# A change to a kernel

A Trainium2 kernel in raw Bass. Each change is traced through the code before it is run; then its result is given, and at the end why.

## The kernel

This version passes the check below. Parts that the changes do not touch are left out, as marked.

~~~python
from contextlib import ExitStack
import numpy as np
import concourse.bass as bass
from concourse import mybir
F32 = mybir.dt.float32
F32R = mybir.dt.float32r
BF16 = mybir.dt.bfloat16
I32 = mybir.dt.int32
ALU = mybir.AluOpType
ACT = mybir.ActivationFunctionType
AXX = mybir.AxisListType.X
P = 128
# ... lines 13 to 19 stand in the diff
class Turn:
    def __init__(self, value, least=None):
        self.value = value
        self.fixed = least is None
# ... lines 24 to 29 stand in the diff
    least = turn.least * per + more
    if turn.fixed and least <= 0:
        return
    assert least > 0
    eng.wait_ge(sem, turn.count(per, more))
class Chain:
    def __init__(self, eng, sem, per):
        self.eng, self.sem, self.per = eng, sem, per
    def begin(self, turn, done=0):
        self.turn, self.n = turn, done
    def link(self, instruction):
        self.n += 1
        instruction.then_inc(self.sem, 1)
        wait(self.eng, self.sem, self.turn, self.per, self.n)
    def end(self):
        assert self.n == self.per, (self.n, self.per)
def build(nc, x_in, w_qkva, gamma_in, router_in, w0_in, w1_in, wo_in, out):
    G, S, D = x_in.shape
    E, _, H = w0_in.shape
    CAP = (2 * S // E + 3) // 4 * 4
    KD = D // P
    TILES = S // P
    HT = TILES // 2
    T = HT * P
    NCH = 3 * D // P
    HC = -(-H // P)
    HLAST = H - (HC - 1) * P
    ROW = D + 4
    GT1, GT2, EX1, TOK = D, D + 1, D + 2, D + 3
    ESLOTS = G * CAP
    NSLOT = E * ESLOTS
# ... lines 61 to 63 left out
    WCOL = 2 * KD * P + D
    STAGES = 4
# ... lines 66 to 68 left out
    slots = nc.dram_tensor("slots", [NSLOT + 2 * S, ROW], F32, kind="Internal").ap()
    sums = nc.dram_tensor("sums", [NTOK + T, D], F32, kind="Internal").ap()
    with ExitStack() as ctx:
        def sb(name, shape, dt=F32):
            return ctx.enter_context(nc.sbuf_tensor(name, shape, dt))
        def sem(name):
            return ctx.enter_context(nc.semaphore(name))
# ... lines 76 to 84 stand in the diff
        wTlo = sb("wTlo", [P, KD, 3 * D], F32R)
        sig = sb("sig", [P, KD, T])
        y = sb("y", [P, 2, KD, T])
        z = sb("z", [P, 2, KD, T])
        x2nT = sb("x2nT", [P, KD, T])
        fill = sb("fill", [P, FJ, ROW])
        whi = sb("whi", [P, HC, WCOL], F32R)
        wlo = sb("wlo", [P, HC, WCOL], F32R)
        stage = sb("stage", [P, STAGES, WCOL])
        hhi = sb("hhi", [P, 3, T], F32R)
        hlo = sb("hlo", [P, 3, T], F32R)
        ident = sb("ident", [P, P])
        before = sb("before", [P, P], BF16)
# ... lines 98 to 105 left out
        tokid = sb("tokid", [P, TILES])
# ... lines 107 to 120 left out
        mx = sb("mx", [P, TILES])
        dl = sb("dl", [P, TILES, E])
# ... lines 123 to 125 left out
        raw = sb("raw", [P, TILES, E])
        eq = sb("eq", [P, TILES, E])
        gate = sb("gate", [P, 2, TILES])
        top = sb("top", [P, 2, TILES])
        mask = sb("mask", [P, 2, TILES, E], BF16)
        cnt1 = sb("cnt1", [P, E])
        pos = sb("pos", [P, 2, TILES, E])
# ... lines 133 to 142 stand in the diff
        hf = y[:, 0]
        bank = [ctx.enter_context(nc.psum_tensor(f"bank{i}", [P, 512], F32)) for i in range(8)]
        tA = bank[0:2]
# ... lines 146 to 153 stand in the diff
        consts_loaded = sem("consts_loaded")
        wq_loaded = sem("wq_loaded")
        consts_made = sem("consts_made")
# ... lines 157 to 168 left out
        place_chain = sem("place_chain")
# ... lines 170 to 176 left out
        split_lo = sem("split_lo")
        a_done = sem("a_done")
        kv_done = sem("kv_done")
        q_done = sem("q_done")
        sig_done = sem("sig_done")
        scan_done = sem("scan_done")
        z_done = sem("z_done")
        back = sem("back")
        x1_done = sem("x1_done")
        stats2 = sem("stats2")
# ... lines 187 to 193 stand in the diff
        logits = sem("logits")
        shifted = sem("shifted")
        exps = sem("exps")
        masks = sem("masks")
        counted = sem("counted")
        routed = sem("routed")
        scattered = sem("scattered")
        scatter_done = sem("scatter_done")
        w_staged = [sem(f"w_staged{i}") for i in range(STAGES)]
        w_hi0 = sem("w_hi0")
        w_split0 = sem("w_split0")
# ... lines 205 to 221 left out
        apart = {eng: sem(f"apart{i}") for i, eng in enumerate((nc.sync, nc.vector, nc.gpsimd))}
        out_stored = sem("out_stored")
        block = ctx.enter_context(nc.Block())
        def stand_apart(eng):
            eng.sem_inc(apart[eng], 1)
        def xslot(g, h, j, n=1):
# ... lines 228 to 238 stand in the diff
        def experts(eng, fn):
            with eng.Fori(0, E - 1) as e:
                fn(Turn(e, 0), False)
            fn(Turn(E - 1), True)
        def weight_loads(sync, e, hc):
            n = P if hc < HC - 1 else HLAST
            c = slice(hc * P, hc * P + n)
            s = hc % STAGES
            ev = e.value
            for k, w in enumerate((w0_in, w1_in)):
                src = w[bass.ds(ev, 1), :, c].rearrange("o (k p) h -> p (o k) h", p=P)
                dst = stage[:, s, k * KD * P:(k + 1) * KD * P].rearrange("p (k h) -> p k h", k=KD)[:, :, 0:n]
                sync.dma_start(dst, src).then_inc(w_staged[s], 16)
# ... lines 252 to 257 stand in the diff
        def chunk_before(hc):
            return hc - STAGES if hc >= STAGES else max(c for c in range(HC) if c % STAGES == hc) - HC
        @block.sync
        def _(sync):
            def wait_apart(signal, turn, per, more):
                wait(sync, signal, turn, per, more)
                if not turn.fixed:
# ... lines 265 to 268 left out
            def load_x(g, h):
                if not g.fixed or g.value >= XSLOTS:
                    wait_apart(x1_stored[h], g, 16, -16 * (XSLOTS - 1))
                    wait_apart(norm2, g, 2, -2 * XSLOTS + h + 1)
# ... lines 273 to 286 left out
            sync.dma_start(wraw, w_qkva.rearrange("(c p) d -> p c d", p=P)).then_inc(wq_loaded, 16)
# ... lines 288 to 296 left out
            sync.dma_start(sums[NTOK:NTOK + T, :].rearrange("(p j) c -> p j c", p=P),
                           fill[:, :, 0:D]).then_inc(sums_tail, 16)
            for n in range(E * FT):
                sync.dma_start(slots[n * T:(n + 1) * T, :].rearrange("(p j) c -> p j c", p=P),
                               fill[:, :, :]).then_inc(prefilled, 16)
                if n == FT:
                    load_x(Turn(2), 0)
                    load_x(Turn(2), 1)
            def step(i):
                for h in range(2):
                    if not i.fixed or i.value < G + 1:
# ... lines 308 to 317 stand in the diff
                step(Turn(i))
            def load_rows(e, t):
                wait_apart(rows_free, e, FT, t + 1)
                sync.wait_ge(scatter_done, 2 * (t + 1) + FREE_SCATTER)
                src = slots[0:NSLOT, :].rearrange("(e s) c -> e s c", e=E)[bass.ds(e.value, 1), t * T:(t + 1) * T, :]
# ... lines 323 to 327 left out
            sync.wait_ge(norm2, 2 * (last_there + 1))
            load_rows(Turn(0), 0)
            sync.wait_ge(w_split0, HC)
            def expert(e, last):
                for t in range(FT):
                    if t < FT - 1:
                        load_rows(e, t + 1)
                    elif not last:
                        load_rows(e.plus(1), 0)
                        for hc in range(HC):
                            wait_apart(w_split, e, HC, HC + chunk_before(hc) + 1)
# ... lines 339 to 347 left out
        def _(pool):
            pool.sem_inc(scatter_done, FREE_SCATTER)
            pool.sem_inc(rows_free, FREE_ROWS)
            pool.memset(ident[:, :], 0.0).then_inc(consts_raw, 1)
# ... lines 352 to 361 left out
            pool.iota(fill[:, :, TOK].bitcast(I32), pattern=[[1, FJ]], base=NTOK,
                      channel_multiplier=FJ).then_inc(fill_made, 1)
            pool.iota(rank[:, :], pattern=[[-1, E]], base=E, channel_multiplier=0,
                      allow_small_or_imprecise_dtypes=True)
            pool.iota(dump[:, :], pattern=[[P, 2 * TILES]], base=NSLOT, channel_multiplier=1,
                      allow_small_or_imprecise_dtypes=True)
            pool.iota(tokid[:, :], pattern=[[P, TILES]], base=0, channel_multiplier=1,
# ... lines 369 to 381 stand in the diff
                pool.tensor_tensor(pw1[:, h, 1, :], ve1[:, h, 1, :], phalf[:, :], ALU.pow).then_inc(pow1, 1)
            def powers2(g, h):
                wait(pool, stats2, g, 2, h + 1)
                pool.tensor_tensor(sc2[:, h, :], ve2[:, h, :], nhalf[:, :], ALU.pow).then_inc(pow2, 1)
            def scatter(g, k, a, b):
# ... lines 387 to 417 stand in the diff
                pool.wait_ge(x1_stored[h], 16 * G)
            def expert(e, last):
                for t in range(FT):
                    wait(pool, y_read, e, FT * FJ, FJ * (t + 1) + FJ)
                    stand_apart(pool)
                    for j in range(FJ):
                        idx = rows2[:, t % 2, j, TOK:TOK + 1].bitcast(I32)
                        pool.indirect_dma_start(sums[:, :], bass.IndirectOffsetOnAxis(idx, 0),
                                                ysb[:, t % 2, j, :], None, compute_op=ALU.add).then_inc(added, 16)
# ... lines 427 to 430 left out
        def _(act):
            act.sem_inc(y_read, FJ)
            act.wait_ge(consts_loaded, 32)
            def sigmoid(g, h, ch):
                wait(act, a_done, g, 4, 2 * h + ch + 1)
                act.activation(sig[:, ch, :], pa[:, :], ACT.Sigmoid).then_inc(sig_done, 1)
            def normalise1(g, h):
                wait(act, fac1, g, 2, h + 1)
                wait(act, t1, g, 2, h)
                for j in range(HT):
                    last = act.activation(xn[:, j, :], xslot(g, h, j), ACT.Identity,
                                          bias=nb1[:, h, j:j + 1], scale=sc1[:, h, j:j + 1])
                last.then_inc(norm1, 1)
            def split1(g, h):
                wait(act, t1, g, 2, h + 1)
                for k in range(KD):
                    act.activation(xThi[:, h, k, :], tA[k][:, :], ACT.Copy, scale=gamma[:, k:k + 1]).then_inc(split_hi, 1)
# ... lines 448 to 463 stand in the diff
                for k in range(KD):
                    act.activation(x2nT[:, k, :], tC[k][:, :], ACT.Copy).then_inc(x2nT_done, 1)
            def exponent(g):
                wait(act, shifted, g, 1, 1)
                act.activation(ex[:, :, :], dl[:, :, :], ACT.Exp).then_inc(exps, 1)
            act.wait_ge(wq_t, 1)
# ... lines 470 to 503 stand in the diff
                    wait(act, ft, e, KD * FT, KD * t + k + 1)
                    act.activation(xThi[:, t % 2, k, :], tA[k][:, :], ACT.Copy).then_inc(fx_hi, 1)
            prepare(Turn(0), 0)
            for h in range(2):
                act.wait_ge(x1_stored[h], 16 * G)
            def next_weights(e, hc):
                staged(act, e.plus(1), hc)
                wait(act, down, e, HC * FT, HC * (FT - 1) + hc + 1 + FREE_DOWN)
                act.activation(whi[:, hc, :], stage[:, hc % STAGES, :], ACT.Copy).then_inc(w_hi, 1)
            def expert(e, last):
                for t in range(FT):
                    fetch = t == FT - 1 and not last
                    for hc in range(HC):
# ... lines 517 to 524 left out
                        act.activation(hhi[0:n, hc % 3, :], hf[0:n, hc % 2, :], ACT.Copy).then_inc(h_hi, 1)
# ... lines 526 to 540 left out
        def _(dve):
# ... lines 542 to 548 left out
            in_choose = Chain(dve, choose_chain, 14)
            in_place = Chain(dve, place_chain, 9)
            in_gate = Chain(dve, gate_chain, FT + 1)
            def statistics1(g, h):
                wait(dve, x_loaded[h], g, 16, 16)
                stand_apart(dve)
                in_stats1.begin(g, 2 * h)
                for j in range(HT):
                    last = dve.bn_stats(st1[:, h, j, :], xslot(g, h, j))
                in_stats1.link(last)
                stand_apart(dve)
                for j in range(HT):
                    last = dve.bn_aggr(mv1[:, h, j, :], st1[:, h, j, :])
                in_stats1.link(last)
                dve.tensor_scalar(ve1[:, h, 0, :], mv1[:, h, :, 1], LN_EPS, None, ALU.add)
                dve.tensor_scalar(ve1[:, h, 1, :], mv1[:, h, :, 1], float(D), None, ALU.mult).then_inc(stats1, 1)
            def factors1(g, h):
                wait(dve, pow1, g, 2, h + 1)
                in_fac1.begin(g, 4 * h)
                in_fac1.link(dve.tensor_tensor(nrm[:, :], pw1[:, h, 0, :], pw1[:, h, 1, :], ALU.mult))
                in_fac1.link(dve.tensor_scalar(rec[:, :], nrm[:, :], NORM_MIN, None, ALU.max))
                in_fac1.link(dve.reciprocal(rec[:, :], rec[:, :]))
                in_fac1.link(dve.scalar_tensor_tensor(out=sc1[:, h, :], in0=pw1[:, h, 0, :], scalar=float(D) ** 0.5,
                                                      in1=rec[:, :], op0=ALU.mult, op1=ALU.mult))
                dve.scalar_tensor_tensor(out=nb1[:, h, :], in0=mv1[:, h, :, 0], scalar=-1.0, in1=sc1[:, h, :],
                                         op0=ALU.mult, op1=ALU.mult).then_inc(fac1, 1)
            def split1(g, h):
                for k in range(KD):
                    wait(dve, split_hi, g, 4, 2 * h + k + 1)
                    dve.scalar_tensor_tensor(out=xTlo[:, h, k, :], in0=tA[k][:, :], scalar=gamma[:, k:k + 1],
                                             in1=xThi[:, h, k, :].bitcast(F32), op0=ALU.mult,
                                             op1=ALU.subtract).then_inc(split_lo, 1)
            def recurrence(g, h, ch):
                n = 2 * h + ch + 1
                wait(dve, sig_done, g, 4, n)
                wait(dve, kv_done, g, 4, n)
                dve.tensor_tensor_scan(y[:, h, ch, :], sig[:, ch, :], pkv[:, :],
                                       0.0 if h == 0 else y[:, 0, ch, T - 1:T], ALU.mult, ALU.add).then_inc(scan_done, 1)
                wait(dve, scan_done, g, 4, n)
                wait(dve, q_done, g, 4, n)
                wait(dve, back, g, 2, h - 1)
                dve.tensor_tensor(z[:, h, ch, :], pq[:, :], y[:, h, ch, :], ALU.mult).then_inc(z_done, 1)
            def residual(g, h):
                wait(dve, back, g, 2, h + 1)
                for m in range(HT // 2):
                    at = xslot(g, h, 2 * m, 2)
                    last = dve.tensor_tensor(at, at, tC[m][:, :], ALU.add)
                last.then_inc(x1_done, 1)
                wait(dve, x1_done, g, 2, h + 1)
                stand_apart(dve)
                in_stats2.begin(g, 2 * h)
                for j in range(HT):
                    last = dve.bn_stats(st2[:, h, j, :], xslot(g, h, j))
                in_stats2.link(last)
                stand_apart(dve)
                for j in range(HT):
                    last = dve.bn_aggr(mv2[:, h, j, :], st2[:, h, j, :])
                in_stats2.link(last)
                dve.tensor_scalar(ve2[:, h, :], mv2[:, h, :, 1], LN_EPS, None, ALU.add).then_inc(stats2, 1)
            def factors2(g, h):
                wait(dve, pow2, g, 2, h + 1)
                dve.scalar_tensor_tensor(out=nb2[:, h, :], in0=mv2[:, h, :, 0], scalar=-1.0, in1=sc2[:, h, :],
                                         op0=ALU.mult, op1=ALU.mult).then_inc(fac2, 1)
            def over_experts(ap):
                return ap.unsqueeze(2).to_broadcast([P, TILES, E])
# ... lines 614 to 626 stand in the diff
                for k in range(2):
                    p = raw if k == 0 else ex
                    link(dve.reduce_max(gate[:, k, :], p[:, :, :], AXX))
                    link(dve.tensor_tensor(eq[:, :, :], p[:, :, :], over_experts(gate[:, k, :]), ALU.is_equal))
                    link(dve.tensor_tensor(dl[:, :, :], eq[:, :, :], ranks, ALU.mult))
                    link(dve.reduce_max(top[:, k, :], dl[:, :, :], AXX))
                    ins = dve.tensor_tensor(mask[:, k, :, :], dl[:, :, :], over_experts(top[:, k, :]), ALU.is_equal)
                    if k == 0:
                        link(ins)
                        link(dve.scalar_tensor_tensor(
                            out=ex[:, :, :].rearrange("p t e -> p (t e)"),
                            in0=mask[:, 0, :, :].rearrange("p t e -> p (t e)"), scalar=0.0,
                            in1=raw[:, :, :].rearrange("p t e -> p (t e)"), op0=ALU.is_equal, op1=ALU.mult))
                    else:
                        ins.then_inc(masks, 1)
                in_choose.end()
            def place(g):
                wait(dve, counted, g, 1, 1)
                in_place.begin(g)
                link = in_place.link
                link(dve.tensor_scalar(cnt1[:, :], tot, float(CAP), None, ALU.min))
                dve.tensor_tensor(pos[:, 0, :, :], cum4[:, 0], mask[:, 0, :, :], ALU.mult)
                link(dve.tensor_tensor(pos[:, 1, :, :], cum4[:, 1],
                                       cnt1[:, :].unsqueeze(1).to_broadcast([P, TILES, E]), ALU.add))
# ... lines 651 to 658 stand in the diff
                                              op0=ALU.mult, op1=ALU.add))
                link(dve.scalar_tensor_tensor(out=slotf2, in0=slotf2, scalar=slotbase[:, :], in1=dump[:, :],
# ... lines 661 to 671 stand in the diff
                in_place.end()
            for k in range(KD):
                for m, (a, b) in enumerate(((0, 512), (512, NCH * P))):
                    dve.wait_ge(wq_hi, 2 * k + m + 1)
# ... lines 676 to 712 stand in the diff
                wait(dve, rows_loaded[p], e, 16 * FT // 2, 16 * (t // 2 + 1))
                dve.scalar_tensor_tensor(out=gsel[:, 0, :], in0=rows2[:, p, :, EX1], scalar=expert_no[:, :],
                                         in1=rows2[:, p, :, GT1], op0=ALU.is_equal, op1=ALU.mult)
                in_gate.begin(e, t)
                in_gate.link(dve.scalar_tensor_tensor(out=gsel[:, 1, :], in0=rows2[:, p, :, EX1],
                                                      scalar=expert_no[:, :], in1=rows2[:, p, :, GT2],
                                                      op0=ALU.not_equal, op1=ALU.mult))
                dve.tensor_tensor(gslot[:, p, :], gsel[:, 0, :], gsel[:, 1, :], ALU.add).then_inc(gate_done, 1)
                for k in range(KD):
                    wait(dve, fx_hi, e, KD * FT, KD * t + k + 1)
                    dve.tensor_tensor(xTlo[:, p, k, :], tA[k][:, :], xThi[:, p, k, :].bitcast(F32),
                                      ALU.subtract).then_inc(fx_lo, 1)
            prepare(Turn(0), 0)
            def next_weights(e, hc):
                wait(dve, w_hi, e, HC, hc + 1)
                dve.tensor_tensor(wlo[:, hc, :], stage[:, hc % STAGES, :], whi[:, hc, :].bitcast(F32),
                                  ALU.subtract).then_inc(w_split, 1)
            def expert(e, last):
                for t in range(FT):
                    fetch = t == FT - 1 and not last
                    for hc in range(HC):
# ... lines 734 to 737 left out
                        dve.tensor_tensor(hf[0:n, hc % 2, :], up[hc % 2][1][0:n, :], gel[0:n, hc % 2, :],
                                          ALU.mult).then_inc(mul_done, 1)
                        wait(dve, h_hi, e, HC * FT, c + 1)
                        dve.tensor_tensor(hlo[0:n, hc % 3, :], hf[0:n, hc % 2, :], hhi[0:n, hc % 3, :].bitcast(F32),
                                          ALU.subtract).then_inc(h_lo, 1)
# ... lines 743 to 755 left out
        def _(pe):
# ... lines 757 to 759 left out
            PARTS = ((0, 0), (0, 1), (1, 0))
            def projection(g, h, ch):
# ... lines 762 to 771 stand in the diff
                            last = pe.matmul(dst[:, :], (wThi, wTlo)[wp][:, k, cols], (xThi, xTlo)[xp][:, h, k, :],
                                             start=m == 0 and k == 0, stop=m == 2 and k == KD - 1)
                    last.then_inc(done, 1)
# ... lines 775 to 780 stand in the diff
                last.then_inc(t1, 1)
            def transpose_back(g, h):
                wait(pe, z_done, g, 4, 2 * h + 2)
                if h == 0:
                    wait(pe, x2nT_done, g, 4, 0)
                else:
                    wait(pe, x1_done, g, 2, 1)
                for j in range(HT):
                    for k in range(KD):
                        at = (j % 2) * D + k * P
                        last = pe.transpose(tC[j // 2][:, at:at + P], z[:, h, k, j * P:(j + 1) * P], ident[:, :])
                last.then_inc(back, 1)
            def transpose2(g, h):
                wait(pe, norm2, g, 2, h + 1)
                if h == 0:
                    wait(pe, x1_done, g, 2, 2)
                else:
# ... lines 798 to 804 stand in the diff
                if h == 0:
                    wait(pe, shifted, g, 1, 0)
                for j in range(HT):
                    for k in range(KD):
                        at = (h * HT + j) * E
                        last = pe.matmul(lg[:, at:at + E], x2nT[:, k, j * P:(j + 1) * P], router[:, k, :],
                                         start=k == 0, stop=k == KD - 1)
# ... lines 812 to 817 stand in the diff
                    for u in range(t):
                        pe.matmul(cum4[:, :, t, :], ones[:, :], mask[:, :, u, :], start=False, stop=u == t - 1)
                for t in range(TILES):
                    last = pe.matmul(tot, ones[:, :], mask[:, 0, t, :], start=t == 0, stop=t == TILES - 1)
                last.then_inc(counted, 1)
            pe.wait_ge(wq_loaded, 16)
            for k in range(KD):
                for c in range(NCH):
                    last = pe.transpose(bank[2 * k + c // 4][:, (c % 4) * P:(c % 4 + 1) * P],
                                        wraw[:, c, k * P:(k + 1) * P], ident[:, :])
            last.then_inc(wq_t, 1)
# ... lines 829 to 858 stand in the diff
                wait(pe, rows_loaded[p], e, 16 * FT // 2, 16 * (t // 2 + 1))
                for k in range(KD):
# ... lines 861 to 866 stand in the diff
            pe.wait_ge(x2nT_done, 4 * G)
            def up_chunk(e, t, hc):
# ... lines 869 to 876 left out
                for w, done in ((0, up0), (1, up1)):
                    for m, (wp, xp) in enumerate(PARTS):
                        for k in range(KD):
                            at = (w * KD + k) * P
                            last = pe.matmul(up[hc % 2][w][0:n, :], (whi, wlo)[wp][:, hc, at:at + n],
                                             (xThi, xTlo)[xp][:, t % 2, k, :],
                                             start=m == 0 and k == 0, stop=m == 2 and k == KD - 1)
                    last.then_inc(done, 1)
            def down_chunk(e, t, hc):
                n = P if hc < HC - 1 else HLAST
# ... lines 887 to 893 stand in the diff
                                         (hhi, hlo)[xp][0:n, hc % 3, j * P:(j + 1) * P],
                                         (whi, wlo)[wp][0:n, hc, 2 * KD * P:WCOL],
# ... lines 896 to 927 left out
~~~

## The check

Each version is built for the chip and then run in the instruction-level simulator with its race detector on. The run must end, and the outputs must be finite and agree with the reference within bounds. A version can fail by a data race, a semaphore race, a deadlock, NaN or inf, wrong values, a read of memory that it has not written, or a refusal by the build. The simulator fills memory that was never written with NaN and refuses most reads of bytes that still belong to an earlier tile.

## Change 1, to the kernel above

~~~diff
--- before.py
+++ after.py
@@ -13,7 +13,7 @@
 PREPARE = 6
 LN_EPS = 1e-5
 NORM_MIN = 1e-12
-FREE_SCATTER = 1
+FREE_SCATTER = 2
 FREE_MUL = 2
 FREE_DOWN = 3
 FREE_ROWS = 2
@@ -24,6 +24,9 @@
         self.least = value if least is None else least
     def plus(self, n):
         return Turn(self.value + n, None if self.fixed else self.least + n)
+    @property
+    def parity(self):
+        return self.least % 2
     def count(self, per, more):
         return self.value * per + more
 def wait(eng, sem, turn, per, more):
@@ -76,9 +79,8 @@
         ROWS2 = 2 * FJ * ROW
         xring = sb("xring", [P, 2 * XG + ROWS2])
         assert ROWS2 >= XG
-        rows = sb("rows", [P, TILES, ROW])
+        rows = sb("rows", [P, 2, TILES, ROW])
         xn = sb("xn", [P, HT, D])
-        x2n = sb("x2n", [P, 2, HT, D])
         xThi = sb("xThi", [P, 2, KD, T], F32R)
         xTlo = sb("xTlo", [P, 2, KD, T], F32R)
         wThi = sb("wThi", [P, KD, 3 * D], F32R)
@@ -133,10 +135,10 @@
         psel = sb("psel", [P, 2, TILES])
         keep = sb("keep", [P, 2, TILES])
         slotf = sb("slotf", [P, 2, TILES])
-        sloti = sb("sloti", [P, 2, TILES], I32)
+        sloti = sb("sloti", [P, 2, 2, TILES], I32)
         gsel = sb("gsel", [P, 2, FJ])
         gslot = sb("gslot", [P, 2, FJ])
-        wraw = x2n[:, :, :, :].rearrange("p a b c -> p (a b c)")[:, 0:NCH * D].rearrange("p (c d) -> p c d", c=NCH)
+        wraw = rows[:, 0].rearrange("p j c -> p (j c)")[:, 0:NCH * D].rearrange("p (c d) -> p c d", c=NCH)
         rows2 = xring[:, 2 * XG:2 * XG + ROWS2].rearrange("p (b j c) -> p b j c", b=2, j=FJ)
         ysb = xring[:, 0:2 * FJ * D].rearrange("p (b j c) -> p b j c", b=2, j=FJ)
         gel = sig
@@ -146,8 +148,8 @@
         pa, pkv, pq = bank[2], bank[3], bank[4]
         tC = bank[5:7]
         lg = bank[7][:, 0:TILES * E]
-        cum = bank[7][:, 128:128 + 2 * TILES * E]
-        tot = bank[7][:, 384:384 + E]
+        cum = tA[1][:, 0:2 * TILES * E]
+        tot = tA[1][:, 256:256 + E]
         up = [bank[2:4], bank[5:7]]
         yb = [bank[4], bank[7]]
         x_loaded = [sem(f"x_loaded{h}") for h in range(2)]
@@ -187,7 +189,6 @@
         pow2 = sem("pow2")
         fac2 = sem("fac2")
         norm2 = sem("norm2")
-        rows_x = sem("rows_x")
         x1_stored = [sem(f"x1_stored{h}") for h in range(2)]
         t2 = sem("t2")
         x2nT_done = sem("x2nT_done")
@@ -228,11 +229,12 @@
             at = (g.value % XSLOTS) * XG + (h * HT + j) * D
             return xring[:, bass.ds(at, n * D)]
         def pipeline(eng, stage_fn):
-            for i in range(-1, 2):
+            for i in range(-2, 2):
                 stage_fn(Turn(i))
-            with eng.Fori(2, G - 1) as i:
+            with eng.Fori(2, G - 2, 2) as i:
                 stage_fn(Turn(i, 2))
-            for i in range(G - 1, G + 2):
+                stage_fn(Turn(i + 1, 3))
+            for i in range(G - 2, G + 2):
                 stage_fn(Turn(i))
         def live(i, ahead):
             return True if not i.fixed else 0 <= i.value + ahead < G
@@ -252,6 +254,7 @@
             sync.dma_start(stage[0:n, s, 2 * KD * P:WCOL],
                            wo_in[bass.ds(ev, 1), c, :].rearrange("o h m -> h (o m)")).then_inc(w_staged[s], 16)
         per_stage = [len(range(s, HC, STAGES)) for s in range(STAGES)]
+        first_chunks = {-1: range(0, 2), 0: range(2, 6), 1: range(6, HC)}
         def staged(eng, e, hc):
             s = hc % STAGES
             wait(eng, w_staged[s], e, 48 * per_stage[s], 48 * (hc // STAGES + 1))
@@ -308,10 +311,13 @@
                         store_x1(i.plus(-1), h)
                     if not i.fixed or i.value + 2 < G:
                         load_x(i.plus(2), h)
+            def first_weights(a, b):
+                for hc in range(a, b):
+                    sync.wait_ge(w_split0, chunk_before(hc) + 1)
+                    weight_loads(sync, Turn(0), hc)
+            first_weights(STAGES, 2 * STAGES)
             step(Turn(1))
-            for hc in range(STAGES, HC):
-                sync.wait_ge(w_split0, chunk_before(hc) + 1)
-                weight_loads(sync, Turn(0), hc)
+            first_weights(2 * STAGES, HC)
             with sync.Fori(2, G - 2) as i:
                 step(Turn(i, 2))
             for i in range(G - 2, G + 1):
@@ -369,13 +375,10 @@
                       allow_small_or_imprecise_dtypes=True)
             pool.memset(slotbase[:, :], float(E * ESLOTS))
             pool.memset(expert_no[:, :], 0.0).then_inc(consts_made, 1)
-            def first_weights(a, b):
-                for hc in range(a, b):
-                    staged(pool, Turn(0), hc)
-                    pool.tensor_copy(whi[:, hc, :], stage[:, hc % STAGES, :]).then_inc(w_hi0, 1)
-                    pool.wait_ge(w_hi0, hc + 1)
-                    pool.tensor_tensor(wlo[:, hc, :], stage[:, hc % STAGES, :], whi[:, hc, :].bitcast(F32),
-                                       ALU.subtract).then_inc(w_split0, 1)
+            def first_weights(hc):
+                pool.wait_ge(w_hi0, hc + 1)
+                pool.tensor_tensor(wlo[:, hc, :], stage[:, hc % STAGES, :], whi[:, hc, :].bitcast(F32),
+                                   ALU.subtract).then_inc(w_split0, 1)
             def powers1(g, h):
                 wait(pool, stats1, g, 2, h + 1)
                 pool.tensor_tensor(pw1[:, h, 0, :], ve1[:, h, 0, :], nhalf[:, :], ALU.pow)
@@ -387,31 +390,35 @@
                 if k == 0 and a == 0:
                     pool.wait_ge(prefilled, 16 * E * FT)
                     wait(pool, routed, g, 1, 1)
-                    wait(pool, rows_x, g, 1, 1)
+                    wait(pool, norm2, g, 2, 2)
+                    stand_apart(pool)
                 for t in range(a, b):
-                    pool.indirect_dma_start(slots[:, :], bass.IndirectOffsetOnAxis(sloti[:, k, t:t + 1], 0),
-                                            rows[:, t, :], None).then_inc(scattered, 16)
+                    pool.indirect_dma_start(slots[:, :], bass.IndirectOffsetOnAxis(sloti[:, g.parity, k, t:t + 1], 0),
+                                            rows[:, g.parity, t, :], None).then_inc(scattered, 16)
                 if k == 1 and b == TILES:
                     wait(pool, scattered, g, 16 * 2 * TILES, 16 * 2 * TILES)
                     pool.sem_inc(scatter_done, 1)
             def step(i):
-                A, C, Dg = live(i, 1), live(i, -1), live(i, -2)
-                if A:
-                    powers1(i.plus(1), 0)
-                if C:
-                    powers2(i.plus(-1), 0)
+                S, B, Dg = live(i, 2), live(i, 0), live(i, -2)
+                first = first_chunks.get(i.value, ()) if i.fixed else ()
+                if S:
+                    powers1(i.plus(2), 0)
+                for hc in first[0:len(first) // 2]:
+                    first_weights(hc)
                 if Dg:
-                    scatter(i.plus(-2), 0, 0, TILES // 2)
-                if C:
-                    powers2(i.plus(-1), 1)
+                    scatter(i.plus(-2), 0, 0, TILES)
+                if S:
+                    powers1(i.plus(2), 1)
+                for hc in first[len(first) // 2:]:
+                    first_weights(hc)
+                if B:
+                    powers2(i, 0)
                 if Dg:
-                    scatter(i.plus(-2), 0, TILES // 2, TILES)
-                if A:
-                    powers1(i.plus(1), 1)
+                    scatter(i.plus(-2), 1, 0, TILES // 2)
+                if B:
+                    powers2(i, 1)
                 if Dg:
-                    scatter(i.plus(-2), 1, 0, TILES)
-                if i.fixed and i.value in (0, 1):
-                    first_weights(*((0, STAGES) if i.value == 0 else (STAGES, HC)))
+                    scatter(i.plus(-2), 1, TILES // 2, TILES)
             pipeline(pool, step)
             pool.wait_ge(sums_tail, 16)
             for h in range(2):
@@ -448,16 +455,11 @@
             def normalise2(g, h):
                 wait(act, fac2, g, 2, h + 1)
                 wait(act, t2, g, 2, h - 1)
-                wait(act, rows_x, g, 1, 0)
+                wait(act, scatter_done, g, 1, FREE_SCATTER - 1)
                 for j in range(HT):
-                    last = act.activation(x2n[:, h, j, :], xslot(g, h, j), ACT.Identity,
+                    last = act.activation(rows[:, g.parity, h * HT + j, 0:D], xslot(g, h, j), ACT.Identity,
                                           bias=nb2[:, h, j:j + 1], scale=sc2[:, h, j:j + 1])
                 last.then_inc(norm2, 1)
-            def copy_rows(g):
-                wait(act, scatter_done, g, 1, FREE_SCATTER)
-                wait(act, norm2, g, 2, 2)
-                act.activation(rows[:, :, 0:D], x2n[:, :, :, :].rearrange("p h j c -> p (h j) c"),
-                               ACT.Copy).then_inc(rows_x, 1)
             def read_t2(g, h):
                 wait(act, t2, g, 2, h + 1)
                 wait(act, logits, g, 2, h)
@@ -470,34 +472,42 @@
             for k in range(KD):
                 for a, b in ((0, 512), (512, NCH * P)):
                     act.activation(wThi[:, k, a:b], bank[2 * k + a // 512][:, 0:b - a], ACT.Copy).then_inc(wq_hi, 1)
+            def first_weights(hc):
+                staged(act, Turn(0), hc)
+                act.activation(whi[:, hc, :], stage[:, hc % STAGES, :], ACT.Copy).then_inc(w_hi0, 1)
             def step(i):
                 A, B, C, Dg = live(i, 1), live(i, 0), live(i, -1), live(i, -2)
-                if Dg:
-                    copy_rows(i.plus(-2))
-                if B:
-                    sigmoid(i, 0, 0)
+                first = first_chunks.get(i.value, ()) if i.fixed else ()
                 if A:
                     normalise1(i.plus(1), 0)
+                if Dg:
+                    exponent(i.plus(-2))
+                if B:
+                    sigmoid(i, 0, 0)
+                for hc in first[0:len(first) // 2]:
+                    first_weights(hc)
+                if C:
+                    normalise2(i.plus(-1), 0)
                 if B:
                     sigmoid(i, 0, 1)
-                if C:
-                    normalise2(i.plus(-1), 0)
                 if A:
                     split1(i.plus(1), 0)
+                if C:
+                    normalise2(i.plus(-1), 1)
                 if B:
                     sigmoid(i, 1, 0)
                 if C:
-                    normalise2(i.plus(-1), 1)
                     read_t2(i.plus(-1), 0)
                 if A:
                     normalise1(i.plus(1), 1)
+                if C:
+                    read_t2(i.plus(-1), 1)
                 if B:
                     sigmoid(i, 1, 1)
+                for hc in first[len(first) // 2:]:
+                    first_weights(hc)
                 if A:
                     split1(i.plus(1), 1)
-                if C:
-                    read_t2(i.plus(-1), 1)
-                    exponent(i.plus(-1))
             pipeline(act, step)
             def prepare(e, t):
                 for k in range(KD):
@@ -614,13 +624,14 @@
             lg3 = lg.rearrange("p (t e) -> p t e", e=E)
             cum4 = cum.rearrange("p (k t e) -> p k t e", k=2, e=E)
             ranks = rank[:, :].unsqueeze(1).to_broadcast([P, TILES, E])
-            def choose(g):
+            def shift(g):
                 wait(dve, logits, g, 2, 2)
                 in_choose.begin(g)
+                in_choose.link(dve.reduce_max(mx[:, :], lg3, AXX))
+                dve.tensor_tensor(dl[:, :, :], lg3, over_experts(mx[:, :]), ALU.subtract).then_inc(shifted, 1)
+            def choose(g):
+                wait(dve, exps, g, 1, 1)
                 link = in_choose.link
-                link(dve.reduce_max(mx[:, :], lg3, AXX))
-                dve.tensor_tensor(dl[:, :, :], lg3, over_experts(mx[:, :]), ALU.subtract).then_inc(shifted, 1)
-                wait(dve, exps, g, 1, 1)
                 link(dve.reduce_sum(sm[:, :], ex[:, :, :], AXX))
                 link(dve.reciprocal(rs[:, :], sm[:, :]))
                 link(dve.tensor_tensor(raw[:, :, :], ex[:, :, :], over_experts(rs[:, :]), ALU.mult))
@@ -651,8 +662,10 @@
                 link(dve.tensor_tensor(pos[:, 1, :, :], pos[:, 1, :, :], mask[:, 1, :, :], ALU.mult))
                 link(dve.reduce_sum(psel[:, :, :].rearrange("p k t -> p (k t)"),
                                     pos[:, :, :, :].rearrange("p k t e -> p (k t) e"), AXX))
-                flat = [a[:, :, :].rearrange("p k t -> p (k t)") for a in (psel, gate, keep, top, slotf, sloti)]
+                flat = [a[:, :, :].rearrange("p k t -> p (k t)")
+                        for a in (psel, gate, keep, top, slotf, sloti[:, g.parity])]
                 psel2, gate2, keep2, top2, slotf2, sloti2 = flat
+                row = rows[:, g.parity]
                 dve.scalar_tensor_tensor(out=keep2, in0=psel2, scalar=float(CAP), in1=gate2,
                                          op0=ALU.is_lt, op1=ALU.mult)
                 link(dve.scalar_tensor_tensor(out=slotf2, in0=top2, scalar=-float(ESLOTS), in1=psel2,
@@ -661,11 +674,11 @@
                                               op0=ALU.add, op1=ALU.subtract))
                 link(dve.scalar_tensor_tensor(out=slotf2, in0=keep2, scalar=0.0, in1=slotf2,
                                               op0=ALU.not_equal, op1=ALU.mult))
-                wait(dve, scatter_done, g, 1, FREE_SCATTER)
+                wait(dve, scatter_done, g, 1, FREE_SCATTER - 1)
                 dve.tensor_tensor(sloti2, slotf2, dump[:, :], ALU.add)
-                dve.tensor_copy(rows[:, :, GT1:GT2 + 1], keep[:, :, :].rearrange("p k t -> p t k"))
-                dve.tensor_scalar(rows[:, :, EX1], top[:, 0, :], -1.0, float(E), ALU.mult, ALU.add)
-                dve.tensor_copy(rows[:, :, TOK].bitcast(I32), tokid[:, :]).then_inc(routed, 1)
+                dve.tensor_copy(row[:, :, GT1:GT2 + 1], keep[:, :, :].rearrange("p k t -> p t k"))
+                dve.tensor_scalar(row[:, :, EX1], top[:, 0, :], -1.0, float(E), ALU.mult, ALU.add)
+                dve.tensor_copy(row[:, :, TOK].bitcast(I32), tokid[:, :]).then_inc(routed, 1)
                 wait(dve, routed, g, 1, 1)
                 link(dve.tensor_scalar(slotbase[:, :], slotbase[:, :], float(CAP), None, ALU.add))
                 link(dve.tensor_scalar(tokid[:, :], tokid[:, :], float(S), None, ALU.add))
@@ -676,37 +689,39 @@
                     dve.tensor_tensor(wTlo[:, k, a:b], bank[2 * k + m][:, 0:b - a],
                                       wThi[:, k, a:b].bitcast(F32), ALU.subtract).then_inc(wq_lo, 1)
             def step(i):
-                A, B, C, Dg = live(i, 1), live(i, 0), live(i, -1), live(i, -2)
+                S, A, B, C, Dg = (live(i, n) for n in (2, 1, 0, -1, -2))
+                if Dg:
+                    shift(i.plus(-2))
                 if A:
-                    statistics1(i.plus(1), 0)
+                    factors1(i.plus(1), 0)
+                if C:
+                    residual(i.plus(-1), 0)
                 if B:
                     recurrence(i, 0, 0)
+                if C:
+                    factors2(i.plus(-1), 0)
+                    residual(i.plus(-1), 1)
+                if B:
+                    recurrence(i, 0, 1)
+                if C:
+                    factors2(i.plus(-1), 1)
+                if A:
+                    split1(i.plus(1), 0)
+                    factors1(i.plus(1), 1)
+                if Dg:
+                    choose(i.plus(-2))
+                if B:
+                    recurrence(i, 1, 0)
+                if S:
+                    statistics1(i.plus(2), 0)
                 if Dg:
                     place(i.plus(-2))
-                if A:
-                    factors1(i.plus(1), 0)
-                if C:
-                    residual(i.plus(-1), 0)
-                if B:
-                    recurrence(i, 0, 1)
-                if C:
-                    factors2(i.plus(-1), 0)
-                    residual(i.plus(-1), 1)
-                if A:
-                    split1(i.plus(1), 0)
-                    statistics1(i.plus(1), 1)
-                if B:
-                    recurrence(i, 1, 0)
-                if C:
-                    factors2(i.plus(-1), 1)
-                if A:
-                    factors1(i.plus(1), 1)
+                if S:
+                    statistics1(i.plus(2), 1)
                 if B:
                     recurrence(i, 1, 1)
                 if A:
                     split1(i.plus(1), 1)
-                if C:
-                    choose(i.plus(-1))
             pipeline(dve, step)
             def prepare(e, t):
                 p = t % 2
@@ -762,10 +777,9 @@
                 n = 2 * h + ch
                 if ch == 0:
                     wait(pe, split_lo, g, 4, 2 * h + 2)
-                for dst, which, free, done in ((pa, 2, sig_done, a_done), (pkv, 1, z_done, kv_done),
-                                               (pq, 0, None, q_done)):
-                    if free is not None:
-                        wait(pe, free, g, 4, n)
+                for dst, which, free, done in ((pa, 2, sig_done, a_done), (pkv, 1, scan_done, kv_done),
+                                               (pq, 0, z_done, q_done)):
+                    wait(pe, free, g, 4, n)
                     cols = slice((which * KD + ch) * P, (which * KD + ch + 1) * P)
                     for m, (wp, xp) in enumerate(PARTS):
                         for k in range(KD):
@@ -775,6 +789,8 @@
             def transpose1(g, h):
                 wait(pe, norm1, g, 2, h + 1)
                 wait(pe, split_lo, g, 4, 2 * h)
+                if h == 1:
+                    wait(pe, routed, g, 1, -2)
                 for j in range(HT):
                     for k in range(KD):
                         last = pe.transpose(tA[k][:, j * P:(j + 1) * P], xn[:, j, k * P:(k + 1) * P], ident[:, :])
@@ -798,7 +814,7 @@
                     wait(pe, x2nT_done, g, 4, 2)
                 for j in range(HT):
                     for k in range(KD):
-                        last = pe.transpose(tC[k][:, j * P:(j + 1) * P], x2n[:, h, j, k * P:(k + 1) * P], ident[:, :])
+                        last = pe.transpose(tC[k][:, j * P:(j + 1) * P], rows[:, g.parity, h * HT + j, k * P:(k + 1) * P], ident[:, :])
                 last.then_inc(t2, 1)
             def route(g, h):
                 wait(pe, x2nT_done, g, 4, 2 * h + 2)
@@ -812,6 +828,7 @@
                 last.then_inc(logits, 1)
             def count(g):
                 wait(pe, masks, g, 1, 1)
+                wait(pe, split_lo, *((g, 4, 4 * 3 + 2) if live(g, 3) else (Turn(G), 4, 0)))
                 cum4 = cum.rearrange("p (k t e) -> p k t e", k=2, e=E)
                 for t in range(TILES):
                     pe.matmul(cum4[:, :, t, :], before[:, :], mask[:, :, t, :], start=True, stop=t == 0)
@@ -829,30 +846,31 @@
             pe.wait_ge(wq_lo, 2 * KD)
             def step(i):
                 A, B, C, Dg = live(i, 1), live(i, 0), live(i, -1), live(i, -2)
+                if C:
+                    transpose_back(i.plus(-1), 0)
                 if B:
                     projection(i, 0, 0)
+                if C:
+                    transpose_back(i.plus(-1), 1)
+                if B:
+                    projection(i, 0, 1)
+                if A:
+                    transpose1(i.plus(1), 0)
+                if C:
+                    transpose2(i.plus(-1), 0)
+                if B:
+                    projection(i, 1, 0)
+                if C:
+                    route(i.plus(-1), 0)
+                    transpose2(i.plus(-1), 1)
                 if Dg:
                     count(i.plus(-2))
-                if C:
-                    transpose_back(i.plus(-1), 0)
-                if B:
-                    projection(i, 0, 1)
-                if C:
-                    transpose_back(i.plus(-1), 1)
-                if A:
-                    transpose1(i.plus(1), 0)
-                if B:
-                    projection(i, 1, 0)
-                if C:
-                    transpose2(i.plus(-1), 0)
                 if B:
                     projection(i, 1, 1)
+                if C:
+                    route(i.plus(-1), 1)
                 if A:
                     transpose1(i.plus(1), 1)
-                if C:
-                    route(i.plus(-1), 0)
-                    transpose2(i.plus(-1), 1)
-                    route(i.plus(-1), 1)
             pipeline(pe, step)
             def prepare(e, t):
                 p = t % 2
@@ -861,6 +879,7 @@
                     for j in range(FJ):
                         last = pe.transpose(tA[k][:, j * P:(j + 1) * P], rows2[:, p, j, k * P:(k + 1) * P], ident[:, :])
                     last.then_inc(ft, 1)
+            pe.wait_ge(routed, G)
             prepare(Turn(0), 0)
             pe.wait_ge(w_split0, HC)
             pe.wait_ge(z_done, 4 * G)
@@ -887,7 +906,6 @@
                 wait(pe, h_lo, e, HC * FT, HC * t + hc + 1)
                 if hc == 0:
                     wait(pe, y_read, e, FT * FJ, FJ * t + FJ)
-                    pe.wait_ge(routed, G)
                 for j in range(FJ):
                     for m, (wp, xp) in enumerate(PARTS):
                         last = pe.matmul(yb[j // 2][:, (j % 2) * D:(j % 2 + 1) * D],
~~~

### Trace

1. Hunks in order.
 - FREE_SCATTER 1→2; `Turn.parity` added.
 - `rows` and `sloti` gain a parity dimension; `x2n` removed; `wraw` moves onto `rows[:, 0]`.
 - `cum`, `tot` move from bank 7 to `tA[1]` (bank 1); `rows_x` removed.
 - `pipeline` unrolled by two, starting at -2; `first_chunks` added.
 - Sync: chunks 4..7 load before `step(Turn(1))`, the rest after.
 - Pool: `first_weights` keeps only the subtract; scatter and powers are reordered.
 - ACT: `normalise2` writes `rows`; `copy_rows` removed; weight copy added; new order.
 - DVE: `choose` split into `shift` and `choose`; statistics run two groups ahead.
 - PE: `pkv` freed by `scan_done`, `pq` by `z_done`; `transpose1` and `count` gain waits; new order; `routed` wait moved to before `prepare`.

2. Loop trips. Fixed -2..1, then `Fori(2, G - 2, 2)` running i and i+1, then G-2..G+1. For even G the pairs are (2,3)…(G-4,G-3), each step once. The shape of G is not printed; odd G would repeat a step. Parity comes from `least`: 2 and 3 match even i and odd i+1, and `plus(-2)` gives 0 and 1. All `live` tests hold inside the loop, since i+2 ≤ G-1.

3. Do loop waits trip `assert least > 0`? `wait(pe, routed, g, 1, -2)` with g=i+1 has least 3-2=1. `wait(act, scatter_done, g, 1, FREE_SCATTER - 1)` has least 1+1=2; in `place`, 0+1=1. All are positive.

4. `rows` reuse. `scatter_done` starts at 2 and gains one per group. Waiting for g+1 means groups 0..g-2 are scattered, exactly the last user of that parity. `transpose2(g-2)` is also a reader; `wait(act, t2, g, 2, h - 1)` asks 2g-1, above 2g-2. `place` writes the four tail columns and `sloti` after the same `scatter_done` count. Columns 0:D plus GT1, GT2, EX1, TOK fill all of ROW, and scatter waits `routed` and `norm2` 2g+2. Closed.

5. `wraw` on `rows[:, 0]`: PE reads it before `wq_t`; `act.wait_ge(wq_t, 1)` precedes any `normalise2`, and DVE waits `wq_hi`, which follows. Closed. The residual lines pair `tC[m]` with two D-wide tiles, so D=256 and NCH*D=1536. The SBUF change is small: `x2n` goes, one more `rows` comes.

6. Bank 1 sharing. In PE step i, `transpose1(i+1,0)` writes tA, then `count(i-2)` writes cum. `count` waits `split_lo` ≥ 4(i-2)+14 = 4(i+1)+2, so both readers of half 0 are done (DVE follows `split_hi`). Then `transpose1(i+1,1)` waits `routed` ≥ i-1, meaning `place(i-2)` has read cum and tot. At the tail, `live(g,3)` is false for g=G-3 and the wait becomes 4G, which DVE step G-2 supplies. `prepare` follows `pe.wait_ge(routed, G)`. Old cum ended at column 384, so it has at most 256 columns and tot at 256 does not overlap it. Each count group finishes before the next `start`, so the PSUM page's bank-wide clear of written-bits harms no open group.

7. `pkv` released on `scan_done`: only the scan reads it, so the bank is free. Is `sig[:, ch]` still protected? Projection N comes after projection N-1, whose kv part waited `scan_done` ≥ N-1, so scans 0..N-2 are done; `sig[:, ch]` was last used by N-2. `sigmoid` N waits `a_done` N+1. Closed exactly. `pq` waits `z_done` N, its only reader.

8. Shift and choose. Link count: 1 + 3 + 6 + 4 = 14, matching `Chain(dve, choose_chain, 14)`. `dl` is read by `exponent` before `choose` (waits `exps`) reuses it. `ex` of the next group is written after the next `shifted`, which DVE issues after `choose`. `lg` is rewritten after `shifted` ≥ g. `mask` is rewritten after `place` waited `counted`.

9. Statistics two ahead. `statistics1(i+2,h)` overwrites `mv1`, `ve1` after `factors1(i+1,h)`, which waited `pow1`. `pw1` is rewritten after `stats1(i+2)`, later on DVE than its read. `sc1`, `nb1` are rewritten in `factors1(i+2,h)`, after `split1(i+1,h)`, which implies `norm1`. `sc2` for (i,h) needs `stats2(i,h)`, which needs `back(i)`; `transpose_back(i,0)` waits `x2nT_done` 4i, so `normalise2(i-1)` has finished.

10. Could the new order deadlock? In a middle step, ACT `normalise2(i-1,0)` needs scatter i-3, the end of Pool step i-1. That sits behind `powers2(i-1,1)`, needing DVE `residual(i-1,1)` in step i, needing PE `transpose_back(i-1,1)` after `projection(i,0,0)`, and `recurrence(i,0,0)`, needing `sigmoid(i,0,0)`. That sigmoid stands before `normalise2` on ACT: no cycle. `projection(i,1,1)` follows `count(i-2)`, which needs `choose` (before `recurrence(i,1,0)`) and `split1(i+1,0)`, both earlier on DVE; `exponent` is early on ACT. `transpose1(i+1,1)` needs `place(i-2)`, whose only PE need is `count`. `statistics1(i+2)` needs the load that waits `norm2(i-1)` (XSLOTS=3, as the ring size suggests) and the x1 store, both from earlier instructions in step i.

11. First weights. ACT writes all `whi` chunks; Pool subtracts after `w_hi0` hc+1; sync reloads a stage slot after `w_split0`, behind both readers. Steps -1, 0, 1 take 0..1, 2..5, 6..HC-1. Chunks 4..7 need `w_split0` 1..4, met in steps -1 and 0. In step 1 the first half runs before `normalise2(0,0)`, while chunks 8 and up load after sync `step(Turn(1))`, which for group 3 needs `norm2(0)`. So the first half must stop at chunk 7: (HC-6)//2 ≤ 2, or HC ≤ 11; HC ≥ 8 is needed for `first_weights(STAGES, 2 * STAGES)`. H is not printed, so HC of 8..11 remains a condition rather than a fault shown.

12. Buffers of the projection: `split1(i+1,0)` rewrites `xThi[:, 0]` after `t1`, issued after `projection(i,0,1)`; half 1 likewise. The TensorE part of the Trainium skill says matmuls complete in program order. Bank 7 as `yb` follows `routed` G on PE. Dump rows of successive groups are separated by the full `scattered` wait.

13. Weighing. No fault appears in the printed lines. What stays open is G odd or HC outside 8..11. The riskiest new access is cum in bank 1, closed by `wait(pe, routed, g, 1, -2)` and the `split_lo` wait in `count`. The forecast is a pass.

Verdict before the run: it passes the check (chance of passing: 80 in 100).

### Result

The version passed the check.

## Why change 1 passed

A near version failed with a data race:

~~~text
PsumBankConflict: PSUM bank conflict (core 0): DVE READ(bank7) and the earlier PE WRITE(bank7) both use PSUM bank 7, partitions 0-31, and nothing orders them: the earlier instruction is PE instruction #421 and engine DVE is only synchronized with PE instructions through #398.
Prior Instruction I-5242 :  PE Matmult out=[dt.float32@bank7_set+48:[[512, 128], [1, 8]]] in=[dt.float32@router_set:[[16, 128], [1, 8]], dt.float32@x2nT_set+256:[[1024, 128], [1, 128]]] start_tensor_calc=True stop_tensor_calc=False tile_size=(128, 128) tile_position=(0, 0) 
[cut]
~~~

From that version to this one:

~~~diff
--- before.py
+++ after.py
@@ -149,6 +149,6 @@
         tC = bank[5:7]
         lg = bank[7][:, 0:TILES * E]
-        cum = bank[7][:, 128:128 + 2 * TILES * E]
-        tot = bank[7][:, 384:384 + E]
+        cum = tA[1][:, 0:2 * TILES * E]
+        tot = tA[1][:, 256:256 + E]
         up = [bank[2:4], bank[5:7]]
         yb = [bank[4], bank[7]]
@@ -790,4 +790,6 @@
                 wait(pe, norm1, g, 2, h + 1)
                 wait(pe, split_lo, g, 4, 2 * h)
+                if h == 1:
+                    wait(pe, routed, g, 1, -2)
                 for j in range(HT):
                     for k in range(KD):
@@ -827,4 +829,5 @@
             def count(g):
                 wait(pe, masks, g, 1, 1)
+                wait(pe, split_lo, *((g, 4, 4 * 3 + 2) if live(g, 3) else (Turn(G), 4, 0)))
                 cum4 = cum.rearrange("p (k t e) -> p k t e", k=2, e=E)
                 for t in range(TILES):
@@ -877,4 +880,5 @@
                         last = pe.transpose(tA[k][:, j * P:(j + 1) * P], rows2[:, p, j, k * P:(k + 1) * P], ident[:, :])
                     last.then_inc(ft, 1)
+            pe.wait_ge(routed, G)
             prepare(Turn(0), 0)
             pe.wait_ge(w_split0, HC)
@@ -903,5 +907,4 @@
                 if hc == 0:
                     wait(pe, y_read, e, FT * FJ, FJ * t + FJ)
-                    pe.wait_ge(routed, G)
                 for j in range(FJ):
                     for m, (wp, xp) in enumerate(PARTS):
~~~

The place most exposed is the router's PSUM storage. The new PE order issues `count(i.plus(-2))`, then `projection(i, 1, 1)` and `route(i.plus(-1), 1)`. Of PE's signals, DVE's `place` waits only for `counted`, so its reads of `cum` and `tot` can run while that route writes `lg`.

The near version kept all three in bank 7. Its message names PE `Matmult` output `bank7_set+48`, width 8, with `x2nT_set+256`: that is `route` at `h == 1`, `j == 2`, `k == 0`. The DVE reader is not named. In the printed lines only `shift` and `place` can be it, and `shift` is ordered with `route` by `logits` and `shifted`, so it is `place`. Disjoint columns do not help: by the message and the PSUM page, two engines may not use one bank and quadrant unordered.

In the kernel before the change, `place(i-2)` stood before `factors2(i-1)` on DVE. Route needs `x2nT_done`, hence `norm2`, hence `fac2`, so it came after `place`. The new DVE order puts `place` after both `factors2` calls.

`cum = tA[1][...]` and `tot = tA[1][...]` remove the meeting. In bank 1, `count` waits for `split_lo` at 4(i-2)+14 = 4(i+1)+2, so half 0 has been read; `wait(pe, routed, g, 1, -2)` holds `transpose1(i+1, 1)` until `place(i-2)` is done; `pe.wait_ge(routed, G)` now precedes `prepare(Turn(0), 0)`.

The trace in hindsight. The forecast was right. Step 6 decided it: it closed both directions of the bank 1 handover, and step 8 closed `lg` through `shifted`. Neither said why `cum` and `tot` left bank 7, which the near run shows.

One clause of step 6 is false: with the shapes below, the old `cum` ended at column 256, not 384. Its bound of 256 columns and its conclusion still hold. The message fixes shapes left open: width 8 gives E = 8, and the 1024 stride of `x2nT` with D = 256 gives T = 512 and TILES = 8, so `cum` takes 128 columns, inside step 6's bound of 256.

Step 10 guessed XSLOTS = 3, and steps 2 and 11 left G and HC open. The pass shows that no hang arose with the shapes run; it does not print those values. It settles nothing about a chip.

To carry over. When work is reordered across engines that share a PSUM bank, recheck for each reader which chain of waits kept another engine's writes to that bank away, even at other columns, since the old issue order may have been that protection.
